# A change to a kernel

A Trainium2 kernel in raw Bass. Each change is traced through the code before it is run; then its result is given, and at the end why.

## The inputs

From the reference program:

~~~python
kernel_name = 'mk_lm_tower_d1_tok_ids1024_r4_60df3b'
~~~

The reference program's inputs, by name, type and shape:

~~~text
x: int32 [1, 2048]
L0_tok_emb_table: float32 [8000, 256]
L0_tok_Wq: float32 [6, 8, 32, 256]
L0_tok_Wk: float32 [6, 8, 32, 256]
L0_tok_Wv: float32 [6, 8, 32, 256]
L0_tok_Wo: float32 [6, 256, 256]
L0_tok_ff_w1: float32 [6, 1024, 256]
L0_tok_ff_b1: float32 [6, 1024]
L0_tok_ff_w2: float32 [6, 256, 1024]
L0_tok_ff_b2: float32 [6, 256]
L0_tok_ln1_w: float32 [6, 256]
L0_tok_ln1_b: float32 [6, 256]
L0_tok_ln2_w: float32 [6, 256]
L0_tok_ln2_b: float32 [6, 256]
L0_attn_Wq: float32 [256, 1024]
L0_attn_Wk: float32 [256, 1024]
L0_attn_Wv: float32 [256, 1024]
L0_attn_Wo: float32 [1024, 256]
L0_attn_bo: float32 [256]
L0_attn_P: float32 [64, 64]
L0_ffn_sg: float32 [704, 256]
L0_ffn_su: float32 [704, 256]
L0_ffn_sd: float32 [256, 704]
L0_ffn_rg: float32 [7, 704, 256]
L0_ffn_ru: float32 [7, 704, 256]
L0_ffn_rd: float32 [7, 256, 704]
L0_ffn_wr: float32 [7, 256]
L0_ffn_rb: float32 [7]
~~~

## The kernel

This version passes the check below. Parts that the changes do not touch are left out, as marked.

~~~python
from contextlib import ExitStack
import numpy as np
import concourse.bass as bass
from concourse import mybir
F32 = mybir.dt.float32
F32R = mybir.dt.float32r
I32 = mybir.dt.int32
U32 = mybir.dt.uint32
ALU = mybir.AluOpType
ACT = mybir.ActivationFunctionType
AX = mybir.AxisListType
RMAX = bass.bass_isa.ReduceOp.max
ds = bass.ds
P = 128
T = 2048
NT = T // P
D = 256
KD = D // P
NL = 6
F = 1024
FC = F // P
GT = 4
NG = NT // GT
GN = GT * P
V = 8000
H = 16
DH = 64
HD = H * DH
NP = H // 2
HALF = HD // 2
HH = H // 2
PW = P + 2
# ... lines 33 to 41 left out
COLV = FC + 4 * KD
LN_EPS = 1e-5
EPS = 1e-4
DN = DH ** -0.25
LG = 4
def build(nc, d, out):
    ctx = ExitStack()
    with ctx:
        def sem(name):
# ... lines 51 to 56 stand in the diff
        y_tok = nc.dram_tensor("y_tok", (2 * T + ND, D), F32, kind="Internal").ap()
        sb = allocator(ctx)
# ... lines 59 to 64 stand in the diff
        lnsd = sb("lnsd", [P, GT])
        lnrs = sb("lnrs", [P, GT])
        wrT = sb("wrT", [P, KD, 8])
# ... lines 68 to 74 stand in the diff
        late = ExitStack()
        lb = allocator(late)
        w1h = lb("w1h", [P, KD, F], F32R)
        xT = lb("xT", [P, KD, GN])
        zT = lb("zT", [P, KD, GN])
        low = ExitStack()
        w1r = allocator(low)("w1r", [P, KD, F])
# ... lines 82 to 98 stand in the diff
        def rows(n):
# ... lines 100 to 108 stand in the diff
        phase = ExitStack()
        sb = allocator(phase)
        colv = sb("colv", [P, NL * COLV])
# ... lines 112 to 118 left out
        def low_part(name, shape):
            low = ExitStack()
            whole = allocator(low)(name + "r", shape)
            low.close()
            return whole, sb(name + "l", shape, F32R)
# ... lines 124 to 130 left out
        idf = sb("idf", [P, NT])
        neg = sb("neg", [P, NT])
        idu = sb("idu", [P, NT], I32)
# ... lines 134 to 139 stand in the diff
        ddk = sb("ddk", [P, NT * HD])
        vx.append(sb("vx1", [P, NP, PW]))
        phase.close()
        phase = ExitStack()
        sb = allocator(phase)
        ctxs = sb("ctxs", [P, NP, P])
        kcol = sb("kcol", [P, NP])
        kcb = sb("kcb", [P, NP, P])
        ctxT = sb("ctxT", [P, NP, P])
        kcum = sb("kcum", [P, HD])
        cmat = sb("cmat", [P, NP, D])
# ... lines 151 to 157 stand in the diff
        qr = sb("qr", [P, 2, HH])
        phase.close()
        both.close()
        sb = allocator(ctx)
# ... lines 162 to 201 left out
        yl = [hn, rT]
        cst, cst_ok, waited = sem("cst"), sem("cst_ok"), sem("waited")
        ids_in, ids_step, gathered = sem("ids_in"), sem("ids_step"), [sem(f"gathered{g}") for g in range(NG)]
        vec_in, rows_in, rows_ok, aw_in = sem("vec_in"), sem("rows_in"), sem("rows_ok"), sem("aw_in")
        mix_in, w1_in, w2_in = sem("mix_in"), sem("w1_in"), sem("w2_in")
        mm_done, mix_ok = sem("mm_done"), sem("mix_ok")
        xn_ok, tx_done, xt_ok = sem("xn_ok"), sem("tx_done"), sem("xt_ok")
        s_done, ln1_step, std1, an_ok = sem("s_done"), sem("ln1_step"), sem("std1"), sem("an_ok")
        ares_half, ares_ok = sem("ares_half"), sem("ares_ok")
# ... lines 211 to 221 stand in the diff
        z0_done, kset = sem("z0_done"), sem("kset")
        v_done, vx_ok, ke_ok, kp_ok, ctx_done = sem("v_done"), sem("vx_ok"), sem("ke_ok"), sem("kp_ok"), sem("ctx_done")
        ctxs_ok, ct_done, ct_ok, kc_done, kc_ok = sem("ctxs_ok"), sem("ct_done"), sem("ct_ok"), sem("kc_done"), sem("kc_ok")
        c_done, c_ok = sem("c_done"), sem("c_ok")
        q_done, qdd_done, qsq_ok, aq_step, qd_ok = sem("q_done"), sem("qdd_done"), sem("qsq_ok"), sem("aq_step"), sem("qd_ok")
        qe_ok, bq_step, qp_ok, tq_done, qT_ok = sem("qe_ok"), sem("bq_step"), sem("qp_ok"), sem("tq_done"), sem("qT_ok")
        o_done, h2_ok, bo_ok = sem("o_done"), sem("h2_ok"), sem("bo_ok")
        ln2p, ln2p_std, ln2p_ok = sem("ln2p"), sem("ln2p_std"), sem("ln2p_ok")
        rw_in, io_ok, rt_done, rT_ok, l_done = sem("rw_in"), sem("io_ok"), sem("rt_done"), sem("rT_ok"), sem("l_done")
        rt_step, pe_exp, hots_ok, cnt_done, slots_ok = sem("rt_step"), sem("pe_exp"), sem("hots_ok"), sem("cnt_done"), sem("slots_ok")
        zero_in, dump_in, scattered, ids_scattered = sem("zero_in"), sem("dump_in"), sem("scattered"), sem("ids_scattered")
        sa_in, sh_in, wall_in, pad_ok = sem("sa_in"), sem("sh_in"), sem("wall_in"), sem("pad_ok")
        xs_in = [sem(f"xs_in{i}") for i in range(2)]
        tu_done, xT1_ok, gu_done, sg_ok = sem("tu_done"), sem("xT1_ok"), sem("gu_done"), sem("sg_ok")
        h_ok, th_done, hhT_ok = sem("h_ok"), sem("th_done"), sem("hhT_ok")
        y_done, y_used = sem("y_done"), sem("y_used")
# ... lines 238 to 244 stand in the diff
        @block.sync
        def _(sp):
            sp.dma_start(ids[:], d["ids"]).then_inc(ids_in, 16)
# ... lines 248 to 257 left out
            sp.dma_start(wk[:], d["wqkv"][:, 1]).then_inc(aw_in, 16)
            sp.dma_start(wqkT[:], d["wqkT"]).then_inc(aw_in, 16)
            sp.dma_start(bp[:], d["bp"]).then_inc(aw_in, 16)
            sp.dma_start(wrT[:], d["wrT"]).then_inc(rw_in, 16)
            sp.dma_start(rb[:], d["rb"].partition_broadcast(P)).then_inc(rw_in, 16)
            with sp.Fori(0, NL - 1) as l:
                sp.wait_ge(mm_done, l + 1)
                sp.dma_start(mixw[:], d["mixw"][ds(l + 1, 1)].rearrange("o p a n -> (o p) a n")).then_inc(mix_in, 16)
                sp.wait_ge(h_done, l * (NG * FC) + NG * FC)
                sp.dma_start(w1r[:], d["w1T"][ds(l + 1, 1)].rearrange("o p a n -> (o p) a n")).then_inc(w1_in, 16)
# ... lines 268 to 278 stand in the diff
                        sp.wait_ge(ares_ok, NL * NG)
                        sp.wait_ge(ta2_ok, 2 * (NG - 1))
# ... lines 281 to 286 stand in the diff
                now = [kd_done, v_done, qdd_done][step]
                if step == 0:
                    for b in range(2):
                        sp.wait_ge(now, 2 * b + 2)
                        hnT_load(b, 2 + b)
                    sp.wait_ge(ta2_ok, 2 * NG)
                with sp.Fori(2 if step == 0 else 1, NT // 2) as i:
# ... lines 294 to 302 left out
            def xs_load(b, r):
                sp.dma_start(xs[b], slots_x[ds(r * P, P), :]).then_inc(xs_in[b], 16)
# ... lines 305 to 327 left out
        def _(pool):
# ... lines 329 to 358 left out
            def tower_output(g):
                hg = hres[:, g * GT * D:(g + 1) * GT * D].rearrange("p (t n) -> p t n", t=GT)
                pool.wait_ge(xn_ok, NL * NG + g + 1)
                pool.tensor_tensor(hg, xn[g][:], rowv[:, 0:1, :].to_broadcast([P, GT, D]), ALU.mult).then_inc(hres_half, 1)
                pool.wait_ge(hres_half, g + 1)
                pool.tensor_tensor(hg, hg, rowv[:, 1:2, :].to_broadcast([P, GT, D]), ALU.add).then_inc(hres_ok, 1)
            for u in range(NG):
                residual(NL - 1, (NL - 1) * NG + u, u % 2)
# ... lines 367 to 370 left out
            pool.wait_ge(ares_ok, NL * NG)
            pool.memset(zero[:], 0.0).then_inc(kset, 1)
            pool.wait_ge(xn_ok, (NL + 1) * NG)
            for b in range(2):
                pool.memset(vx[b][:, :, P:PW], 1.0).then_inc(kset, 1)
            pool.wait_ge(kset, 1)
            for i in range(NR):
                pool.dma_start(slots_x[i * P:(i + 1) * P, :], zero[:, 0:D]).then_inc(zero_in, 16)
# ... lines 379 to 386 stand in the diff
            pool.iota(ioui[:], [[1, NR]], base=0, channel_multiplier=0).then_inc(io_ok, 1)
            pool.wait_ge(io_ok, 1)
            pool.affine_select(out=tri[:], in_=ones[:], compare_op=ALU.is_gt, fill=0.0, base=0,
# ... lines 390 to 398 left out
            for k in range(2):
                for t in range(NT):
                    at = bass.IndirectOffsetOnAxis(ap=sloti[:, k * NT + t:k * NT + t + 1], axis=0)
                    pool.indirect_dma_start(out=slots_x, out_offset=at, in_=hn[:, t * D:(t + 1) * D], in_offset=None)\
                        .then_inc(scattered, 16)
            for j in range(2 * NT):
                at = bass.IndirectOffsetOnAxis(ap=sloti[:, j:j + 1], axis=0)
# ... lines 406 to 415 left out
        def _(pe):
            def mm_mix(l):
                pe.wait_ge(mix_in, l * 16 + 16)
                for ic in range(KD):
                    for jc in range(KD):
# ... lines 421 to 426 stand in the diff
                    for t in range(GT):
                        mm = pe.transpose(bank[c][:, t * P:(t + 1) * P], xn[g][:, t, c * P:(c + 1) * P], ident[:])
                mm.then_inc(tx_done, 1)
            def turn_a(n, b):
                pe.wait_ge(an_ok, n + 1)
                for c in range(KD):
                    for t in range(GT):
                        mm = pe.transpose(bank[c][:, t * P:(t + 1) * P], an[b][:, t, c * P:(c + 1) * P], ident[:])
                mm.then_inc(ta_done, 1)
            def turn_z(n):
                pe.wait_ge(zt_ok, n * 2 + 2)
                for t in range(GT):
                    for c in range(KD):
                        at = t % 2 * D + c * P
                        mm = pe.transpose(bank[t // 2][:, at:at + P], zT[:, c, t * P:(t + 1) * P], ident[:])
                    if t % 2:
                        mm.then_inc(tz_done, 1)
# ... lines 444 to 451 left out
            def split_product(dst, parts, first, last):
                (wh, wl), (xh, xl) = parts
                pe.matmul(dst, wh, xh, start=first, stop=False)
                pe.matmul(dst, wh, xl, start=False, stop=False)
                return pe.matmul(dst, wl, xh, start=False, stop=last)
# ... lines 457 to 477 left out
            def group(l, u, first, last):
                n = l * NG + u
                before = not first or u > 0
                ahead2 = not last or u + 2 < NG
                ahead1 = not last or u + 1 < NG
                widen(l, n)
                if u == 2 and not last:
                    pe.wait_ge(an_ok, n + 2)
                    mm_mix(l + 1)
                if before:
                    pe.wait_ge(s2_ok, n * 2)
# ... lines 489 to 494 stand in the diff
                    turn_a(n + 1, (u + 1) % 2)
                narrow(l, n, 1)
                if ahead2:
                    pe.wait_ge(an_ok, n + 2)
# ... lines 499 to 511 left out
            pe.wait_ge(an_ok, 1)
# ... lines 513 to 517 left out
            with pe.Fori(1, NL - 1) as l:
                for u in range(NG):
# ... lines 520 to 588 stand in the diff
                    for p in range(NP):
# ... lines 590 to 617 stand in the diff
                for p in range(4):
                    mm = pe.transpose(bank[4 + hf][:, p * P:(p + 1) * P], qp[hf][:, p * P:(p + 1) * P], ident[:])
                mm.then_inc(tq_done, 1)
            def attended(i, j):
                b, hf = j // 2 % 2, j % 2
                pe.wait_ge(qT_ok, i * 4 + (j + 1))
                if hf == 0:
                    pe.wait_ge(h2_ok, i * 2 + (j // 2 + 1))
                for p in range(4):
                    mm = pe.matmul(bank[6 + b][:, 0:D], qT[hf][:, p, :], cmat[:, hf * 4 + p, :],
# ... lines 628 to 635 stand in the diff
                    turn_features(0, j - 2)
            with pe.Fori(1, NT // 2) as i:
                for j in range(4):
                    query(i, j)
                    attended(i, j - 3)
                    turn_features(i, j - 2)
            def turn_r(p):
# ... lines 643 to 645 left out
                for j in range(4):
                    at = (2 * p + j // 2) * D + j % 2 * P
                    mm = pe.transpose(bank[p % 2][:, j * P:(j + 1) * P], hn[:, at:at + P], ident[:])
                mm.then_inc(rt_done, 1)
            last = NT // 2 - 1
            attended(last, 1)
            pe.wait_ge(qd_ok, 2 * NT - 1 + 2)
# ... lines 653 to 754 left out
        def _(act):
            def widened(l, n, chunks):
                for c in chunks:
                    act.wait_ge(h_done, n * FC + (c + 1))
                    alone(act)
                    for dst in (hTh, hTr):
                        ins = act.activation(dst[:, c, :], bank[4 + c % 2][:], ACT.Relu, bias=colv[:, ds(l * COLV + c, 1)])
                    ins.then_inc(h_evac, 1)
            def turned(done, n, dsts, l, at, ok):
                act.wait_ge(done, n + 1)
                alone(act)
                for dst in dsts:
                    for c in range(KD):
                        ins = act.activation(dst[:, c, :], bank[c][:], ACT.Identity,
                                             scale=colv[:, ds(l * COLV + (at + c), 1)],
                                             bias=colv[:, ds(l * COLV + (at + KD + c), 1)])
                ins.then_inc(ok, 1)
# ... lines 772 to 775 left out
            def high(w_in, l, whole, part, ok):
                act.wait_ge(w_in, l * 16 + 16)
                act.activation(part[:], whole[:], ACT.Copy).then_inc(ok, 1)
            def narrowed(n, half):
                act.wait_ge(z_done, n * 2 + (half + 1))
                act.activation(zT[:, half, :], bank[6 + half][:], ACT.Copy).then_inc(zt_ok, 1)
            def root(step, n, i, std):
                act.wait_ge(step, n * 3 + 2)
                act.activation(sd[i][:], mv[i][:, :, 1], ACT.Sqrt, bias=eps_t[:, 0:1]).then_inc(std, 1)
            def root_group(g):
# ... lines 786 to 791 stand in the diff
                if u == 0:
                    high(w2_in, l, w2r, w2h, w2h_ok)
# ... lines 794 to 799 stand in the diff
                    root(ln2_step, n - 1, 1, std2)
                narrowed(n, 0)
                if not last or u + 1 < NG:
                    turned_a(l, u, n, 1)
# ... lines 804 to 809 stand in the diff
                    high(w1_in, l + 1, w1r, w1h, w1h_ok)
                narrowed(n, 1)
# ... lines 812 to 820 left out
            with act.Fori(1, NL - 1) as l:
                for u in range(NG):
# ... lines 823 to 846 stand in the diff
                    act.wait_ge(dg_ok, i * 4 + (j + 1))
                    act.activation(sq[j % 2][:], bank[2 * (j % 2)][:], ACT.Square, scale=0.25).then_inc(sq_ok, 1)
            act.sem_inc(sq_ok, 2)
# ... lines 850 to 857 stand in the diff
            with act.Fori(0, NT // 2) as i:
                for b in range(2):
                    act.wait_ge(ctx_done, i * 2 + (b + 1))
                    alone(act)
                    act.activation(kp[b][:], ddk[:, ds(i * (2 * HD) + b * HD, HD)], ACT.Exp, bias=nmx[:, 0:1])\
                        .then_inc(ke_ok, 1)
                    for hf in range(2):
# ... lines 865 to 884 stand in the diff
                act.activation(qe[j % 2][:], qd[j % 2][:], ACT.Exp).then_inc(qe_ok, 1)
            def pair_root(i):
# ... lines 887 to 897 stand in the diff
                for j in range(4):
                    q_turned(i, j - 3)
                    if j == 3:
                        pair_root(i)
                    q_square(i, j)
                    q_exp(i, j - 1)
            def tokens_turned(p):
                act.wait_ge(rt_done, p + 1)
                act.activation(rT[:, p * 2 * D:(p + 1) * 2 * D], bank[p % 2][:], ACT.Copy).then_inc(rT_ok, 1)
            last = NT // 2 - 1
            q_turned(last, 1)
            q_exp(last, 3)
# ... lines 910 to 979 left out
        def _(dve):
# ... lines 981 to 995 left out
            def statistics(n, i, src, step):
                for t in range(GT):
                    ins = dve.bn_stats(stat[i][:, t, :], src(t))
# ... lines 999 to 1001 left out
                for t in range(GT):
                    ins = dve.bn_aggr(mv[i][:, t, :], stat[i][:, t, :])
                ins.then_inc(step, 1)
            def normalise(n, i, src, step, std, dst, ok):
# ... lines 1006 to 1008 left out
                for t in range(GT):
                    ins = dve.tensor_scalar(dst[:, t, :], src(t), mv[i][:, t, 0:1], rs[i][:, t:t + 1], ALU.subtract, ALU.mult)
# ... lines 1011 to 1020 left out
            def sum2(n, b):
                dve.wait_ge(xn_ok, n + NG)
                dve.wait_ge(ares_ok, n + 1)
                for half in range(2):
                    dve.wait_ge(tz_done, n * 2 + (half + 1))
                    dve.tensor_tensor(s2[:, 2 * half:2 * half + 2, :].rearrange("p a n -> p (a n)"), bank[half][:],
                                      ares[b][:, 2 * half:2 * half + 2, :].rearrange("p a n -> p (a n)"), ALU.add)\
                        .then_inc(s2_ok, 1)
            def norm2(n, g):
                dve.wait_ge(s2_ok, n * 2 + 2)
                statistics(n, 1, lambda t: s2[:, t, :], ln2_step)
                normalise(n, 1, lambda t: s2[:, t, :], ln2_step, std2, xn[g], xn_ok)
            def low(high_ok, value, whole, high_part, part, ok):
                dve.wait_ge(high_ok, value)
                dve.tensor_tensor(part, whole, high_part, ALU.subtract).then_inc(ok, 1)
            def low_h(n, chunks):
                for c in chunks:
                    low(h_evac, n * FC + (c + 1), hTr[:, c, :], hTh[:, c, :], hTl[:, c, :], h_split)
            def group(l, u, first, last):
                n = l * NG + u
                before = not first or u > 0
                ahead1 = not last or u + 1 < NG
# ... lines 1043 to 1046 left out
                low_h(n, range(0, 4))
                if u == 0:
                    low(w2h_ok, l + 1, w2r[:], w2h[:], w2l[:], w2_ok)
# ... lines 1050 to 1055 stand in the diff
                    norm2(n - 1, (u - 1) % NG)
                if ahead1:
                    low(at_evac, n + 2, aTr[:], aTh[:], aTl[:], at_ok)
                if u == NG - 1 and not last:
                    low(w1h_ok, l + 2, w1r[:], w1h[:], w1l[:], w1_ok)
# ... lines 1061 to 1066 left out
            low(w1h_ok, 1, w1r[:], w1h[:], w1l[:], w1_ok)
# ... lines 1068 to 1073 left out
            def norm_group(g):
                dve.wait_ge(hres_ok, g + 1)
                if g > 0:
                    dve.wait_ge(lnb_ok, g)
                for t in range(GT):
                    at = (g * GT + t) * D
                    ins = dve.bn_stats(lnst[:, t, :], hres[:, at:at + D])
                ins.then_inc(lnb_step, 1)
                dve.wait_ge(lnb_step, 3 * g + 1)
                for t in range(GT):
                    ins = dve.bn_aggr(lnm4[:, 2 * t:2 * t + 2], lnst[:, t, :])
                ins.then_inc(lnb_step, 1)
# ... lines 1086 to 1088 left out
                for t in range(GT):
                    at = slice((g * GT + t) * D, (g * GT + t + 1) * D)
                    ins = dve.tensor_scalar(hn[:, at], hres[:, at], lnm4[:, 2 * t:2 * t + 1], lnrs[:, t:t + 1],
                                            ALU.subtract, ALU.mult)
                ins.then_inc(lnb_ok, 1)
            for u in range(NG):
# ... lines 1095 to 1104 stand in the diff
            def spread(ap):
# ... lines 1106 to 1112 stand in the diff
                    dve.tensor_reduce(mxk[:, ds(i * 4 + j, 1)], bank[2 * hf + 1][:], AX.X, ALU.max)
                    dve.wait_ge(sq_ok, i * 4 + (j + 3))
                    dve.tensor_reduce(dg[hf][:], heads(sq[hf][:]), AX.X, ALU.add).then_inc(dg_ok, 1)
# ... lines 1116 to 1121 stand in the diff
            dve.tensor_scalar(nmx[:], mxa[:], -1.0, None, ALU.mult).then_inc(nmx_ok, 1)
            with dve.Fori(0, NT // 2) as i:
# ... lines 1124 to 1133 stand in the diff
                    dve.tensor_copy(ctxs[r, 3 * c:3 * c + np_, r], src[r, :, r]).then_inc(ctxs_ok, 1)
                dve.tensor_copy(kcol[:, 3 * c:3 * c + np_], src[:, :, P]).then_inc(ctxs_ok, 1)
            dve.wait_ge(ctxs_ok, 10)
            for k in range(2):
                dve.tensor_copy(kcb[:, 4 * k:4 * k + 4, :], kcol[:, 4 * k:4 * k + 4].unsqueeze(2).to_broadcast([P, 4, P]))\
# ... lines 1139 to 1145 stand in the diff
                dve.wait_ge(qdd_done, i * 4 + (j + 1))
                dve.tensor_reduce(qs[:, 0, :], heads(src[:]), AX.X, ALU.max)
                dve.wait_ge(qsq_ok, i * 4 + (j + 3))
                dve.tensor_reduce(qs[:, 1, :], heads(qsq[hf][:]), AX.X, ALU.add).then_inc(aq_step, 1)
                dve.wait_ge(aq_step, i * 8 + (2 * j + 1))
                dve.tensor_tensor(qs[:, 2, :], qs[:, 0, :], qs[:, 1, :], ALU.add).then_inc(aq_step, 1)
                dve.wait_ge(aq_step, i * 8 + (2 * j + 2))
# ... lines 1153 to 1163 stand in the diff
                dve.wait_ge(tq_done, i * 4 + (j + 1))
                dve.scalar_tensor_tensor(out=heads(qp[hf][:]), in0=heads(qe[hf][:]), scalar=EPS, in1=spread(qr[:, 1, :]),
                                         op0=ALU.add, op1=ALU.mult).then_inc(qp_ok, 1)
            def residual(i, b):
                dve.wait_ge(o_done, i * 2 + (b + 1))
                dve.tensor_tensor(hres[:, ds(i * (2 * D) + b * D, D)], bank[6 + b % 2][:, 0:D],
                                  hres[:, ds(i * (2 * D) + b * D, D)], ALU.add).then_inc(h2_ok, 1)
            def pair_stats(i, b):
                dve.wait_ge(h2_ok, i * 2 + (b + 1))
                alone(dve)
                dve.bn_stats(lnst[:, b, :], hres[:, ds(i * (2 * D) + (b - 2) * D, D)]).then_inc(ln2p, 1)
            def pair_aggr(i):
# ... lines 1176 to 1178 left out
                for b in range(2):
                    ins = dve.bn_aggr(lnm4[:, 2 * b:2 * b + 2], lnst[:, b, :])
                ins.then_inc(ln2p, 1)
            def pair_apply(i):
# ... lines 1183 to 1186 left out
                for b in range(2):
                    at = ds(i * (2 * D) + (b - 2) * D, D)
                    ins = dve.tensor_scalar(hn[:, at], hres[:, at], lnm4[:, 2 * b:2 * b + 1], lnrs[:, b:b + 1],
# ... lines 1190 to 1199 stand in the diff
                    features(0, j - 2)
            with dve.Fori(1, NT // 2) as i:
                for j in range(4):
# ... lines 1203 to 1211 left out
            last = NT // 2 - 1
# ... lines 1213 to 1250 left out
            for t in range(NT):
                ins = dve.max(top[:, t, :], pr[:, t, :])
# ... lines 1253 to 1255 left out
            for t in range(NT):
                ins = dve.max_index(idx[:, t, :], top[:, t, :], pr[:, t, :])
# ... lines 1258 to 1311 left out
            for t in range(NT):
                at = slice(t * D, (t + 1) * D)
# ... lines 1314 to 1320 left out
def kernel(**inputs):
# ... lines 1322 to 1327 left out
    wq = a["L0_tok_Wq"].reshape(NL, D, D)
# ... lines 1329 to 1367 left out
~~~

## The check

Each version is built for the chip and then run in the instruction-level simulator with its race detector on. The run must end, and the outputs must be finite and agree with the reference within bounds. A version can fail by a data race, a semaphore race, a deadlock, NaN or inf, wrong values, a read of memory that it has not written, or a refusal by the build. The simulator fills memory that was never written with NaN and refuses most reads of bytes that still belong to an earlier tile.

## Change 1, to the kernel above

~~~diff
--- before.py
+++ after.py
@@ -51,6 +51,11 @@
             return ctx.enter_context(nc.semaphore(name))
         def allocator(stack):
             return lambda name, shape, dt=F32: stack.enter_context(nc.sbuf_tensor(name, shape, dt))
+        def beneath(*specs):
+            stack = ExitStack()
+            made = [allocator(stack)(name, shape, F32R) for name, shape in specs]
+            stack.close()
+            return made if len(made) > 1 else made[0]
         bank = [ctx.enter_context(nc.psum_tensor(f"bank{i}", [P, 512], F32)) for i in range(8)]
         slots_x = nc.dram_tensor("slots_x", (NR * P, D), F32, kind="Internal").ap()
         slots_a = nc.dram_tensor("slots_a", (NR * P, 1), I32, kind="Internal").ap()
@@ -59,6 +64,7 @@
         ident = sb("ident", [P, P])
         eps_t = sb("eps_t", [P, 1])
         hres = sb("hres", [P, NT * D])
+        hnh = beneath(("hnh", [P, NT * D]))
         hn = sb("hn", [P, NT * D])
         lnst = sb("lnst", [P, GT, 6])
         lnm4 = sb("lnm4", [P, GT * 2])
@@ -68,7 +74,10 @@
         rb = sb("rb", [P, 8])
         both = ExitStack()
         sb = allocator(both)
+        wkl = beneath(("wkl", [P, KD, HD]))
+        wqh = beneath(("wqh", [P, KD, HD]))
         wk = sb("wk", [P, KD, HD])
+        wvh, wpqh = beneath(("wvh", [P, KD, HD]), ("wpqh", [P, KD, HD]))
         wqkT = sb("wqkT", [P, 2, NP, D])
         bp = sb("bp", [P, P])
         rowv = sb("rowv", [P, 3, D])
@@ -82,17 +91,23 @@
         low.close()
         w1l = lb("w1l", [P, KD, F], F32R)
         late.close()
+        wkh = beneath(("wkh", [P, KD, HD]))
+        wql = beneath(("wql", [P, KD, HD]))
         wq = sb("wq", [P, KD, HD])
         wo = sb("wo", [P, NP, D])
+        wvl = beneath(("wvl", [P, KD, HD]))
         wv = sb("wv", [P, KD, HD])
+        wpkl = beneath(("wpkl", [P, KD, HD]))
         early = sb("early", [P, 4 * KD * D])
         eye2 = early[:, 0:KD * D].rearrange("p (k n) -> p k n", k=KD)
         mixT = early[:, KD * D:2 * KD * D].rearrange("p (k n) -> p k n", k=KD)
         mixw = early[:, 2 * KD * D:4 * KD * D].rearrange("p (k n) -> p k n", k=4)
         wpk = early[:, 0:KD * HD].rearrange("p (k n) -> p k n", k=KD)
+        hnl = beneath(("hnl", [P, NT * D]))
         tokens_mem = sb("tokens_mem", [P, NT * D])
         xn = [tokens_mem[:, g * GT * D:(g + 1) * GT * D].rearrange("p (t n) -> p t n", t=GT) for g in range(NG)]
         hnT_all = tokens_mem
+        wpql, hth0, hth1, htl0, htl1 = beneath(("wpql", [P, KD, HD]), *((f"hnT{k}{i}", [P, KD, P]) for k in "hl" for i in range(2)))
         rows_mem = sb("rows_mem", [P, 3 * NL * D])
         ln1row = rows_mem[:].rearrange("p (a n) -> p a n", a=3)
         at = [0]
@@ -100,9 +115,11 @@
             at[0] += n
             return rows_mem[:, at[0] - n:at[0]]
         wpq = rows(KD * HD).rearrange("p (k n) -> p k n", k=KD)
-        hnT = [rows(KD * P).rearrange("p (k n) -> p k n", k=KD) for i in range(2)]
-        zero = rows(512)
+        hnTh, hnTl = [hth0, hth1], [htl0, htl1]
+        tile_mem = [rows(KD * P) for i in range(4)]
+        zero = rows(3 * PW)
         sq = [rows(HALF) for i in range(2)]
+        qt = sq
         dg = [rows(HH) for i in range(2)]
         mxk = rows(2 * NT)
         mx1, mxa, nmx = rows(1), rows(1), rows(1)
@@ -134,6 +151,7 @@
         phase.close()
         phase = ExitStack()
         sb = allocator(phase)
+        wpkh = beneath(("wpkh", [P, KD, HD]))
         kp = [sb(f"kp{i}", [P, HD]) for i in range(2)]
         vx = [sb("vx0", [P, NP, PW])]
         sb("gap", [P, 288])
@@ -151,7 +169,7 @@
         qsq = [sb(f"qsq{i}", [P, HALF]) for i in range(2)]
         qd = [sb(f"qd{i}", [P, HALF]) for i in range(2)]
         qe = [sb(f"qe{i}", [P, HALF]) for i in range(2)]
-        qt = sb("qt", [P, HALF])
+        ekc = sb("ekc", [P, 2 * HH])
         qp = [sb(f"qp{i}", [P, HALF]) for i in range(2)]
         qT = [sb(f"qT{i}", [P, 4, P]) for i in range(2)]
         qs = sb("qs", [P, 4, HH])
@@ -211,11 +229,15 @@
         w1h_ok, w1_ok, w2h_ok, w2_ok = sem("w1h_ok"), sem("w1_ok"), sem("w2h_ok"), sem("w2_ok")
         ta_done, at_evac, at_ok = sem("ta_done"), sem("at_evac"), sem("at_ok")
         h_done, h_evac, h_split = sem("h_done"), sem("h_evac"), sem("h_split")
-        zt_ok, tz_done, late_in = sem("zt_ok"), sem("tz_done"), sem("late_in")
+        zt_ok, tz_done = sem("zt_ok"), sem("tz_done")
         z_done, s2_ok, ln2_step, std2 = sem("z_done"), sem("s2_ok"), sem("ln2_step"), sem("std2")
         hres_half, hres_ok = sem("hres_half"), sem("hres_ok")
         lnb_step, lnb_std, lnb_ok = sem("lnb_step"), sem("lnb_std"), sem("lnb_ok")
-        wp_done, wp_ok, ta2_done, ta2_ok = sem("wp_done"), sem("wp_ok"), sem("ta2_done"), sem("ta2_ok")
+        wv_in, wo_in, wq_in, kc2_ok = sem("wv_in"), sem("wo_in"), sem("wq_in"), sem("kc2_ok")
+        wkh_ok, wkl_ok, wvh_ok, wvl_ok = sem("wkh_ok"), sem("wkl_ok"), sem("wvh_ok"), sem("wvl_ok")
+        wqh_ok, wql_ok, wpql_ok, qt_ok = sem("wqh_ok"), sem("wql_ok"), sem("wpql_ok"), sem("qt_ok")
+        wp_done, wp_evac, wpkl_ok = sem("wp_done"), sem("wp_evac"), sem("wpkl_ok")
+        ta2_done, ta2_evac, ta2_ok = sem("ta2_done"), sem("ta2_evac"), sem("ta2_ok")
         hnT_in = [sem(f"hnT_in{i}") for i in range(2)]
         k_done, kd_done, sq_ok, dg_ok, ddk_ok = sem("k_done"), sem("kd_done"), sem("sq_ok"), sem("dg_ok"), sem("ddk_ok")
         mx_step, mxa_ok, nmx_ok = sem("mx_step"), sem("mxa_ok"), sem("nmx_ok")
@@ -238,7 +260,11 @@
         y_out = [sem(f"y_out{i}") for i in range(2)]
         y_in = [sem(f"y_in{g}") for g in range(NT // LG)]
         f_step, yo_ok, o_out = sem("f_step"), sem("yo_ok"), sem("o_out")
+        cbank = [6, 7, 3]
+        cmat_bank = [6, 7, 4, 5]
         gub, thb, yb, xb, cb = [bank[0], bank[1], bank[4], bank[5]], [bank[2], bank[3]], bank[6], bank[7], bank[7]
+        def normed_bank(i):
+            return bank[(2 if i < 2 * (NG - 1) else 6) + i % 2]
         block = ctx.enter_context(nc.Block())
         def alone(eng):
             eng.sem_inc(waited, 1)
@@ -268,11 +294,11 @@
                 sp.wait_ge(z_done, l * (2 * NG) + 2 * NG)
                 sp.dma_start(w2r[:], d["w2T"][ds(l + 1, 1)].rearrange("o p a n -> (o p) a n")).then_inc(w2_in, 16)
             sp.wait_ge(tz_done, NL * NG * 2)
-            sp.dma_start(wv[:], d["wqkv"][:, 2]).then_inc(late_in, 16)
-            sp.dma_start(wq[:], d["wqkv"][:, 0]).then_inc(late_in, 16)
-            sp.dma_start(wo[:], d["wo"]).then_inc(late_in, 16)
+            sp.dma_start(wv[:], d["wqkv"][:, 2]).then_inc(wv_in, 16)
+            sp.dma_start(wo[:], d["wo"]).then_inc(wo_in, 16)
             def hnT_load(b, t):
-                sp.dma_start(hnT[b][:].rearrange("p a n -> p (a n)"), hnT_all[:, ds(t * D, D)]).then_inc(hnT_in[b], 16)
+                for part, whole in ((tile_mem[b], hn), (tile_mem[2 + b], hnT_all)):
+                    sp.dma_start(part, whole[:, ds(t * D, D)]).then_inc(hnT_in[b], 16)
             for step, (used, per) in enumerate([(None, 0), (kd_done, 2), (v_done, 2)]):
                 for b in range(2):
                     if step == 0:
@@ -281,6 +307,8 @@
                     else:
                         sp.wait_ge(used, per * (NT - 1 + b))
                     hnT_load(b, b)
+                if step == 1:
+                    sp.dma_start(wq[:], d["wqkv"][:, 0]).then_inc(wq_in, 16)
                 if step == 2:
                     sp.wait_ge(ctx_done, NT + 2)
                     sp.dma_start(wsh[:], d["we"][NE]).then_inc(sh_in, 16)
@@ -379,8 +407,21 @@
             pool.wait_ge(lnb_ok, NG)
             pool.tensor_tensor(hres[:].rearrange("p (t n) -> p t n", t=NT), hres[:].rearrange("p (t n) -> p t n", t=NT),
                                rowv[:, 2:3, :].to_broadcast([P, NT, D]), ALU.add).then_inc(bo_ok, 1)
+            pool.wait_ge(wp_evac, 8)
+            pool.tensor_tensor(wpql[:], wpq, wpqh[:], ALU.subtract).then_inc(wpql_ok, 1)
+            pool.wait_ge(wvh_ok, 1)
+            pool.tensor_tensor(wvl[:], wv[:], wvh[:], ALU.subtract).then_inc(wvl_ok, 1)
             pool.wait_ge(mx_step, 1)
             pool.partition_all_reduce(mxa[:], mx1[:], P, RMAX).then_inc(mxa_ok, 1)
+            pool.wait_ge(wqh_ok, 1)
+            pool.tensor_tensor(wql[:], wq[:], wqh[:], ALU.subtract).then_inc(wql_ok, 1)
+            pool.wait_ge(kc_ok, 2)
+            with pool.Fori(0, NT // 2) as i:
+                for j in range(4):
+                    pool.wait_ge(qe_ok, i * 4 + (j + 1))
+                    pool.wait_ge(qp_ok, i * 4 + (j + 1))
+                    pool.tensor_tensor(qt[j % 2], qe[j % 2][:], kcum[:, j % 2 * HALF:(j % 2 + 1) * HALF], ALU.mult)\
+                        .then_inc(qt_ok, 1)
             pool.wait_ge(h2_ok, NT + 2)
             pool.memset(ones[:], 1.0).then_inc(io_ok, 1)
             pool.iota(io8i[:], [[1, MU]], base=0, channel_multiplier=0).then_inc(io_ok, 1)
@@ -421,6 +462,18 @@
                         mm = pe.matmul(bank[2][:, ic * D:(ic + 1) * D], mixw[:, jc, ic * P:(ic + 1) * P],
                                        mixw[:, KD + jc, :], start=(jc == 0), stop=(jc == KD - 1))
                 mm.then_inc(mm_done, 1)
+            def turn_normed(i):
+                pe.wait_ge(lnb_ok, i // 2 + 1)
+                if i < 2:
+                    pe.wait_ge(an_ok, NL * NG)
+                elif i < 2 * (NG - 1):
+                    pe.wait_ge(ta2_evac, i - 1)
+                else:
+                    pe.wait_ge(wp_evac, 8)
+                for j in range(4):
+                    t, c = 2 * i + j // 2, j % 2
+                    mm = pe.transpose(normed_bank(i)[:, j * P:(j + 1) * P], hn[:, t * D + c * P:t * D + (c + 1) * P], ident[:])
+                mm.then_inc(ta2_done, 1)
             def turn_x(n, g):
                 pe.wait_ge(xn_ok, n + 1)
                 for c in range(KD):
@@ -489,6 +542,9 @@
                 if ahead2:
                     turn_x(n + 2, (u + 2) % NG)
                 narrow(l, n, 0)
+                if last and u == NG - 1:
+                    for i in range(2):
+                        turn_normed(i)
                 if ahead1:
                     if ahead2:
                         pe.wait_ge(xt_ok, n + 3)
@@ -520,69 +576,61 @@
                     group(l, u, False, False)
             for u in range(NG):
                 group(NL - 1, u, False, True)
+            for i in range(2, 2 * (NG - 1)):
+                turn_normed(i)
             pe.wait_ge(aw_in, 48)
             pe.wait_ge(h_evac, NL * NG * FC)
-            def turn_normed(i):
-                pe.wait_ge(lnb_ok, i // 2 + 1)
-                if i >= 2:
-                    pe.wait_ge(ta2_ok, i - 1)
-                for j in range(4):
-                    t, c = 2 * i + j // 2, j % 2
-                    mm = pe.transpose(bank[4 + i % 2][:, j * P:(j + 1) * P], hn[:, t * D + c * P:t * D + (c + 1) * P], ident[:])
-                mm.then_inc(ta2_done, 1)
-            for i in range(2 * (NG - 1)):
-                turn_normed(i)
-            pe.wait_ge(s2_ok, NL * NG * 2)
-            pe.wait_ge(an_ok, NL * NG)
             i = 0
             for w in (1, 0):
                 for ic in range(KD):
                     for hf in range(2):
                         if i >= 4:
-                            pe.wait_ge(wp_ok, i - 3)
+                            pe.wait_ge(wp_evac, i - 3)
                         for q in range(4):
-                            mm = pe.matmul(bank[i % 4][:, q * P:(q + 1) * P], wqkT[:, w, hf * 4 + q, ic * P:(ic + 1) * P],
+                            mm = pe.matmul(bank[4 + i % 4][:, q * P:(q + 1) * P], wqkT[:, w, hf * 4 + q, ic * P:(ic + 1) * P],
                                            bp[:], start=True, stop=True)
                         mm.then_inc(wp_done, 1)
                         i += 1
             def project(b, dst, w, hf, done):
+                wh, wl = (x[:, :, hf * HALF:(hf + 1) * HALF] for x in w)
                 for kc in range(KD):
-                    mm = pe.matmul(bank[dst][:], hnT[b][:, kc, :], w[:, kc, hf * HALF:(hf + 1) * HALF],
-                                   start=(kc == 0), stop=(kc == KD - 1))
+                    mm = split_product(bank[dst][:], ((hnTh[b][:, kc, :], hnTl[b][:, kc, :]), (wh[:, kc, :], wl[:, kc, :])),
+                                       kc == 0, kc == KD - 1)
                 mm.then_inc(done, 1)
-            pe.wait_ge(wp_ok, 8)
+            pe.wait_ge(wkl_ok, 1)
+            pe.wait_ge(wpkl_ok, 1)
+            pe.wait_ge(s2_ok, NL * NG * 2)
+            pe.wait_ge(ta2_evac, 2 * (NG - 1))
             def key_pair(i):
                 for b in range(2):
-                    pe.wait_ge(hnT_in[b], i * 16 + 16)
+                    pe.wait_ge(hnT_in[b], i * 32 + 32)
                     for hf in range(2):
                         w = i * 4 + (2 * b + hf)
                         pe.wait_ge(sq_ok, w + 1)
-                        project(b, 2 * hf, wk, hf, k_done)
+                        project(b, 2 * hf, (wkh, wkl), hf, k_done)
                         pe.wait_ge(ddk_ok, w + 1)
-                        project(b, 2 * hf + 1, wpk, hf, kd_done)
+                        project(b, 2 * hf + 1, (wpkh, wpkl), hf, kd_done)
             key_pair(0)
             for i in (2 * NG - 2, 2 * NG - 1):
                 turn_normed(i)
             with pe.Fori(1, NT // 2) as i:
                 key_pair(i)
-            pe.wait_ge(s2_ok, NL * NG * 2)
-            pe.wait_ge(late_in, 48)
             pe.sem_inc(ctx_done, 2)
             pe.sem_inc(tq_done, 2)
-            cbank = [6, 7, 0]
-            pe.wait_ge(ta2_ok, 2 * NG)
+            pe.wait_ge(ta2_evac, 2 * NG)
             pe.wait_ge(kset, 3)
-            pe.wait_ge(sq_ok, 2 * NT + 2)
+            pe.wait_ge(wvl_ok, 1)
+            pe.wait_ge(ddk_ok, 2 * NT + 2)
             for c in range(3):
                 mm = pe.matmul(bank[cbank[c]][:, 0:3 * PW], zero[:, 0:P], zero[:, 0:3 * PW], start=True, stop=False,
                                skip_group_check=True)
             mm.then_inc(z0_done, 1)
             with pe.Fori(0, NT // 2) as i:
                 for b in range(2):
-                    pe.wait_ge(hnT_in[b], i * 16 + 16 * (NT // 2 + 1))
+                    pe.wait_ge(hnT_in[b], i * 32 + 32 * (NT // 2 + 1))
                     for hf in range(2):
                         pe.wait_ge(vx_ok, i * 4 + (2 * b + hf + 1))
-                        project(b, 4 + hf, wv, hf, v_done)
+                        project(b, 4 + hf, (wvh, wvl), hf, v_done)
                 for b in range(2):
                     pe.wait_ge(kp_ok, i * 2 + (b + 1))
                     pe.wait_ge(vx_ok, i * 4 + (2 * b + 4))
@@ -590,28 +638,14 @@
                         mm = pe.matmul(bank[cbank[p // 3]][:, (p % 3) * PW:(p % 3 + 1) * PW], kp[b][:, p * P:(p + 1) * P],
                                        vx[b][:, p, :], start=False, stop=False, skip_group_check=True)
                     mm.then_inc(ctx_done, 1)
-            pe.wait_ge(ctxs_ok, 12)
-            for p in range(NP):
-                mm = pe.transpose(bank[1 + p // 4][:, (p % 4) * P:(p % 4 + 1) * P], ctxs[:, p, :], ident[:])
-            mm.then_inc(ct_done, 1)
-            for p in range(NP):
-                mm = pe.matmul(bank[3 + p // 4][:, (p % 4) * P:(p % 4 + 1) * P], kcb[:, p, :], ident[:], start=True, stop=True)
-            mm.then_inc(kc_done, 1)
-            pe.wait_ge(ct_ok, 2)
-            for p in range(NP):
-                mm = pe.matmul(bank[(5 + p // 2) % 8][:, (p % 2) * D:(p % 2 + 1) * D], ctxT[:, p, :], wo[:, p, :],
-                               start=True, stop=True)
-            mm.then_inc(c_done, 1)
-            pe.wait_ge(c_ok, 4)
-            pe.wait_ge(kc_ok, 2)
             def query(i, j):
                 b, hf, w = j // 2 % 2, j % 2, i * 4 + j
                 if hf == 0:
-                    pe.wait_ge(hnT_in[b], i * 16 + 16 * (NT + 1 + j // 4))
+                    pe.wait_ge(hnT_in[b], i * 32 + 32 * (NT + 1 + j // 4))
                 pe.wait_ge(qsq_ok, w + 1)
-                project(b, 2 * hf, wq, hf, q_done)
+                project(b, 2 * hf, (wqh, wql), hf, q_done)
                 pe.wait_ge(qd_ok, w + 1)
-                project(b, 2 * hf + 1, wpq, hf, qdd_done)
+                project(b, 2 * hf + 1, (wpqh, wpql), hf, qdd_done)
             def turn_features(i, j):
                 hf = j % 2
                 pe.wait_ge(qp_ok, i * 4 + (j + 3))
@@ -628,8 +662,32 @@
                                    start=(hf == 0 and p == 0), stop=(hf == 1 and p == 3))
                 if hf == 1:
                     mm.then_inc(o_done, 1)
+            pe.wait_ge(wql_ok, 1)
+            pe.wait_ge(wpql_ok, 1)
+            pe.wait_ge(wo_in, 16)
+            query(0, 0)
+            pe.wait_ge(ctxs_ok, 12)
+            for p in range(NP):
+                mm = pe.transpose(bank[4 + p // 4][:, (p % 4) * P:(p % 4 + 1) * P], ctxs[:, p, :], ident[:])
+            mm.then_inc(ct_done, 1)
+            for p in range(NP):
+                mm = pe.matmul(bank[2 + p // 4][:, (p % 4) * P:(p % 4 + 1) * P], kcb[:, p, :], ident[:], start=True, stop=True)
+            mm.then_inc(kc_done, 1)
+            for p in range(NP):
+                if p == 4:
+                    pe.wait_ge(ct_ok, 2)
+                elif p == 0:
+                    pe.wait_ge(ct_ok, 1)
+                mm = pe.matmul(bank[cmat_bank[p // 2]][:, (p % 2) * D:(p % 2 + 1) * D], ctxT[:, p, :], wo[:, p, :],
+                               start=True, stop=True)
+                if p % 2:
+                    mm.then_inc(c_done, 1)
+            pe.wait_ge(kc_ok, 2)
             for j in range(4):
-                query(0, j)
+                if j > 0:
+                    query(0, j)
+                if j == 2:
+                    pe.wait_ge(c_ok, 4)
                 if j == 3:
                     attended(0, 0)
                 if j >= 2:
@@ -786,6 +844,12 @@
                 act.wait_ge(lnb_step, 3 * g + 2)
                 act.activation(lnsd[:], lnm4[:].rearrange("p (t k) -> p t k", k=2)[:, :, 1], ACT.Sqrt,
                                bias=eps_t[:, 0:1]).then_inc(lnb_std, 1)
+            def normed_turned(i):
+                act.wait_ge(ta2_done, i + 1)
+                act.wait_ge(hres_ok, i // 2 + 1)
+                for dst in (hnh, hnT_all):
+                    ins = act.activation(dst[:, i * 512:(i + 1) * 512], normed_bank(i)[:], ACT.Copy)
+                ins.then_inc(ta2_evac, 1)
             def group(l, u, first, last):
                 n = l * NG + u
                 widened(l, n, range(0, 4))
@@ -794,6 +858,9 @@
                 if not last or u + 1 < NG:
                     root(ln1_step, n + 1, 0, std1)
                 widened(l, n, range(4, FC))
+                if last and u == NG - 1:
+                    act.wait_ge(aw_in, 48)
+                    act.activation(wkh[:], wk[:], ACT.Copy).then_inc(wkh_ok, 1)
                 if not last or u + 2 < NG:
                     turned_x(l, u, n, 2)
                 if not first or u > 0:
@@ -804,6 +871,8 @@
                 if last and u == 2:
                     root_group(0)
                 if last and u == 3:
+                    normed_turned(0)
+                    normed_turned(1)
                     root_group(1)
                     root_group(2)
                 if u == NG - 1 and not last:
@@ -823,24 +892,25 @@
                     group(l, u, False, False)
             for u in range(NG):
                 group(NL - 1, u, False, True)
-            def normed_turned(i):
-                act.wait_ge(ta2_done, i + 1)
-                act.wait_ge(hres_ok, i // 2 + 1)
-                act.activation(hnT_all[:, i * 512:(i + 1) * 512], bank[4 + i % 2][:], ACT.Copy).then_inc(ta2_ok, 1)
-            for i in range(2 * (NG - 1)):
+            for i in (2, 3):
                 normed_turned(i)
             root(ln2_step, NL * NG - 1, 1, std2)
+            for i in range(4, 2 * (NG - 1)):
+                normed_turned(i)
             act.wait_ge(mix_ok, NL)
             act.wait_ge(ares_ok, NL * NG)
+            act.wait_ge(xn_ok, (NL + 1) * NG)
             i = 0
-            for w in (wpk, wpq):
+            for high_part, whole in ((wpkh, wpk), (wpqh, wpq)):
                 for ic in range(KD):
                     for hf in range(2):
                         act.wait_ge(wp_done, i + 1)
-                        act.activation(w[:, ic, hf * HALF:(hf + 1) * HALF], bank[i % 4][:], ACT.Copy, scale=DN)\
-                            .then_inc(wp_ok, 1)
+                        for w in (high_part, whole):
+                            ins = act.activation(w[:, ic, hf * HALF:(hf + 1) * HALF], bank[4 + i % 4][:], ACT.Copy, scale=DN)
+                        ins.then_inc(wp_evac, 1)
                         i += 1
-            root_group(NG - 1)
+                if high_part is wpkh:
+                    root_group(NG - 1)
             def key_squares(i):
                 for j in range(4):
                     act.wait_ge(k_done, i * 4 + (j + 1))
@@ -850,8 +920,16 @@
             key_squares(0)
             for i in (2 * NG - 2, 2 * NG - 1):
                 normed_turned(i)
+            act.wait_ge(wv_in, 16)
+            act.activation(wvh[:], wv[:], ACT.Copy).then_inc(wvh_ok, 1)
             with act.Fori(1, NT // 2) as i:
                 key_squares(i)
+            def q_square(i, j):
+                act.wait_ge(q_done, i * 4 + (j + 1))
+                act.activation(qsq[j % 2][:], bank[2 * (j % 2)][:], ACT.Square, scale=0.25).then_inc(qsq_ok, 1)
+            act.wait_ge(kd_done, 2 * NT)
+            act.wait_ge(wq_in, 16)
+            act.activation(wqh[:], wq[:], ACT.Copy).then_inc(wqh_ok, 1)
             act.sem_inc(vx_ok, 2)
             act.wait_ge(nmx_ok, 1)
             act.wait_ge(kset, 3)
@@ -865,20 +943,19 @@
                         act.wait_ge(v_done, i * 4 + (2 * b + hf + 1))
                         act.activation(vx[b][:, 4 * hf:4 * hf + 4, 0:P], bank[4 + hf][:].rearrange("p (a n) -> p a n", a=4),
                                        ACT.Copy).then_inc(vx_ok, 1)
+            act.sem_inc(qsq_ok, 2)
+            q_square(0, 0)
             act.wait_ge(ct_done, 1)
             for k in range(2):
-                act.activation(ctxT[:, 4 * k:4 * k + 4, :].rearrange("p a n -> p (a n)"), bank[1 + k][:], ACT.Copy)\
+                act.activation(ctxT[:, 4 * k:4 * k + 4, :].rearrange("p a n -> p (a n)"), bank[4 + k][:], ACT.Copy)\
                     .then_inc(ct_ok, 1)
-            act.wait_ge(c_done, 1)
             for k in range(4):
-                act.activation(cmat[:, 2 * k:2 * k + 2, :].rearrange("p a n -> p (a n)"), bank[(5 + k) % 8][:], ACT.Copy)\
+                act.wait_ge(c_done, k + 1)
+                act.activation(cmat[:, 2 * k:2 * k + 2, :].rearrange("p a n -> p (a n)"), bank[cmat_bank[k]][:], ACT.Copy)\
                     .then_inc(c_ok, 1)
             def q_turned(i, j):
                 act.wait_ge(tq_done, i * 4 + (j + 3))
                 act.activation(qT[j % 2][:].rearrange("p a n -> p (a n)"), bank[4 + j % 2][:], ACT.Copy).then_inc(qT_ok, 1)
-            def q_square(i, j):
-                act.wait_ge(q_done, i * 4 + (j + 1))
-                act.activation(qsq[j % 2][:], bank[2 * (j % 2)][:], ACT.Square, scale=0.25).then_inc(qsq_ok, 1)
             def q_exp(i, j):
                 act.wait_ge(qd_ok, i * 4 + (j + 3))
                 act.wait_ge(qp_ok, i * 4 + (j + 1))
@@ -887,11 +964,11 @@
                 act.wait_ge(ln2p, i * 4 - 1)
                 act.activation(lnsd[:, 0:2], lnm4[:, 0:4].rearrange("p (t k) -> p t k", k=2)[:, :, 1], ACT.Sqrt,
                                bias=eps_t[:, 0:1]).then_inc(ln2p_std, 1)
-            act.sem_inc(qsq_ok, 2)
             for j in range(4):
                 if j == 3:
                     q_turned(0, 0)
-                q_square(0, j)
+                if j > 0:
+                    q_square(0, j)
                 if j >= 1:
                     q_exp(0, j - 1)
             with act.Fori(1, NT // 2) as i:
@@ -1050,6 +1127,8 @@
                 if ahead1:
                     norm1(n + 1, (u + 1) % 2)
                 low_h(n, range(4, FC))
+                if last and u == NG - 1:
+                    low(wkh_ok, 1, wk[:], wkh[:], wkl[:], wkl_ok)
                 if u == 2 and not last:
                     mixed(l + 1)
                 if before:
@@ -1095,10 +1174,18 @@
                 group(NL - 1, u, False, True)
                 if u == 2:
                     norm_group(0)
+            def low_normed(i):
+                at = slice(i * 512, (i + 1) * 512)
+                low(ta2_evac, i + 1, hnT_all[:, at], hnh[:, at], hnl[:, at], ta2_ok)
+            low_normed(0)
+            low_normed(1)
             norm_group(1)
             norm_group(2)
             sum2(NL * NG - 1, (NG - 1) % 2)
             norm2(NL * NG - 1, NG - 1)
+            for i in range(2, 2 * (NG - 1)):
+                low_normed(i)
+            low(wp_evac, 4, wpk, wpkh[:], wpkl[:], wpkl_ok)
             norm_group(NG - 1)
             def heads(ap):
                 return ap.rearrange("p (h n) -> p h n", n=DH)
@@ -1106,7 +1193,7 @@
                 return ap.unsqueeze(2).to_broadcast([P, HH, DH])
             dve.sem_inc(dg_ok, 2)
             dve.sem_inc(ddk_ok, 2)
-            with dve.Fori(0, NT // 2) as i:
+            def key_exponents(i):
                 for j in range(4):
                     hf = j % 2
                     dve.wait_ge(kd_done, i * 4 + (j + 1))
@@ -1116,6 +1203,11 @@
                     dve.wait_ge(dg_ok, i * 4 + (j + 3))
                     dve.tensor_tensor(heads(ddk[:, ds(i * (4 * HALF) + j * HALF, HALF)]), heads(bank[2 * hf + 1][:]),
                                       spread(dg[hf][:]), ALU.subtract).then_inc(ddk_ok, 1)
+            key_exponents(0)
+            for i in (2 * NG - 2, 2 * NG - 1):
+                low_normed(i)
+            with dve.Fori(1, NT // 2) as i:
+                key_exponents(i)
             dve.wait_ge(ddk_ok, 2 * NT + 2)
             dve.tensor_reduce(mx1[:], mxk[:], AX.X, ALU.max).then_inc(mx_step, 1)
             dve.wait_ge(mxa_ok, 1)
@@ -1124,10 +1216,11 @@
                 for b in range(2):
                     dve.wait_ge(ke_ok, i * 2 + (b + 1))
                     dve.tensor_scalar(kp[b][:], kp[b][:], EPS, None, ALU.add).then_inc(kp_ok, 1)
+            dve.sem_inc(qd_ok, 2)
             dve.wait_ge(ctx_done, NT + 2)
             dve.memset(ctxs[:], 0.0).then_inc(ctxs_ok, 1)
             dve.wait_ge(ctxs_ok, 1)
-            for c, (bk, np_) in enumerate([(6, 3), (7, 3), (0, 2)]):
+            for c, (bk, np_) in enumerate(zip(cbank, (3, 3, 2))):
                 src = bank[bk][:, 0:np_ * PW].rearrange("p (a n) -> p a n", n=PW)
                 for k in range(2):
                     r = slice(k * DH, (k + 1) * DH)
@@ -1139,7 +1232,11 @@
                     .then_inc(ctxs_ok, 1)
             dve.wait_ge(kc_done, 1)
             for k in range(2):
-                dve.tensor_copy(kcum[:, k * HALF:(k + 1) * HALF], bank[3 + k][:]).then_inc(kc_ok, 1)
+                dve.tensor_copy(kcum[:, k * HALF:(k + 1) * HALF], bank[2 + k][:]).then_inc(kc_ok, 1)
+            dve.wait_ge(kc_ok, 2)
+            dve.tensor_reduce(ekc[:], heads(kcum[:]), AX.X, ALU.add).then_inc(kc2_ok, 1)
+            dve.wait_ge(kc2_ok, 1)
+            dve.tensor_scalar(ekc[:], ekc[:], EPS, None, ALU.mult).then_inc(kc2_ok, 1)
             def exponents(i, j):
                 hf = j % 2
                 src = bank[2 * hf + 1]
@@ -1153,11 +1250,10 @@
                 dve.tensor_tensor(heads(qd[hf][:]), heads(src[:]), spread(qs[:, 2, :]), ALU.subtract).then_inc(qd_ok, 1)
             def features(i, j):
                 hf = j % 2
-                dve.wait_ge(qe_ok, i * 4 + (j + 1))
-                dve.scalar_tensor_tensor(out=qt[:], in0=qe[hf][:], scalar=EPS, in1=kcum[:, hf * HALF:(hf + 1) * HALF],
-                                         op0=ALU.add, op1=ALU.mult).then_inc(bq_step, 1)
+                dve.wait_ge(qt_ok, i * 4 + (j + 1))
+                dve.tensor_reduce(qr[:, 0, :], heads(qt[hf]), AX.X, ALU.add).then_inc(bq_step, 1)
                 dve.wait_ge(bq_step, i * 12 + (3 * j + 1))
-                dve.tensor_reduce(qr[:, 0, :], heads(qt[:]), AX.X, ALU.add).then_inc(bq_step, 1)
+                dve.tensor_tensor(qr[:, 0, :], qr[:, 0, :], ekc[:, hf * HH:(hf + 1) * HH], ALU.add).then_inc(bq_step, 1)
                 dve.wait_ge(bq_step, i * 12 + (3 * j + 2))
                 dve.reciprocal(qr[:, 1, :], qr[:, 0, :]).then_inc(bq_step, 1)
                 dve.wait_ge(bq_step, i * 12 + (3 * j + 3))
@@ -1190,10 +1286,10 @@
                                             ALU.subtract, ALU.mult)
                 ins.then_inc(ln2p_ok, 1)
             dve.sem_inc(ln2p_ok, 1)
-            dve.sem_inc(qd_ok, 2)
             dve.sem_inc(qp_ok, 2)
             dve.sem_inc(h2_ok, 2)
             dve.wait_ge(bo_ok, 1)
+            dve.wait_ge(kc2_ok, 2)
             for j in range(1, 4):
                 exponents(0, j - 1)
                 if j >= 2:
~~~

### Trace

1. Hunks in order.
- `beneath` allocates F32R names and closes their stack, so the next tensor takes the same bytes.
- `hnh` lies under `hn`; `wkl` and `wqh` under `wk`; `wvh`, `wpqh` under `wqkT`; `wkh`, `wql` under `wq`; `wvl` under `wv`; `wpkl` under `early`; `hnl` under `tokens_mem`; `wpql` and four `hnT` tiles under `rows_mem`; `wpkh` under `kp`.
- `rows`: four `tile_mem`, a `zero` of 390, `qt = sq`. New `ekc`.
- Semaphores are split or added; `cbank` is [6,7,3], `cmat_bank` [6,7,4,5], `normed_bank` 2/3 then 6/7.
- SP: late loads are split, `hnT_load` is two DMAs, `wq` loads in step 1.
- Pool: three subtractions and the `qt` loop.
- PE: `turn_normed` is earlier, products are split, `query(0, 0)` precedes the context transposes.
- ACT: high parts, `wp_evac`, moved squares. DVE: low parts, `ekc`, new `features`.

2. Does `rows_mem` hold the new list? It has 3*6*256 = 4608 floats. 2048 + 4*256 + 390 + 1024 + 16 + 32 + 3 = 4537. It fits unless the left-out lines take more than 71. `wpql` fills 0..2047, then `hnTh0`, `hnTh1`, `hnTl0`, `hnTl1` at 256 each, the order of `tile_mem[0..3]`. The `*(... for k in "hl" for i in range(2))` order agrees.

3. Do `hnh` and `hn` collide? PE transposes i read `hn` columns 512i..512i+511, then give `ta2_done` = i+1. ACT waits for that and writes the same columns. `norm_group` writes other columns. `hnT_all` columns 512i are `xn[i//2]`, last read by `tower_output`, closed by `act.wait_ge(hres_ok, i // 2 + 1)`. DVE then subtracts in place after `ta2_evac` i+1. SP needs `ta2_ok` 6, then 8 before tile 4 and on.

4. Later `pair_apply` writes `hn` tiles 2i-2 and 2i-1 while SP copies query tiles from `hn`. Those tiles were copied before their query; `h2_ok` follows `o_done`, which follows the PE wait on `hnT_in`. The order holds.

5. `hnT_in` arithmetic: two DMAs give 32 per tile, and each buffer gets 8 tiles a step. Key trip 0 waits 32, trip 7 waits 256; value trip 0 waits 288, trip 7 512; query trip 0 waits 544. The next load of a buffer follows use of the old one, so every wait is for the full total in flight. The DMA page's warning about shared in-flight counts is met.

6. Deadlock in the last tower group? PE `turn_normed(0)` at u=3 needs `lnb_ok` 1 and `an_ok` 24. DVE gives both before its u=3 group: `norm1(n + 1)` at u=2, then `norm_group(0)`. ACT takes `narrowed(n, 0)`, evacuates 0 and 1, then `root_group(1)`. DVE `low_normed(0)`, `low_normed(1)` precede `norm_group(1)`, so no cycle. `turn_normed(2)` needs `ta2_evac` 1 and `lnb_ok` 2. ACT then does 2 and 3, the last `root`, and 4 and 5; DVE passes `norm_group(2)`, `norm2`, then `low_normed(2)` on. `xn_ok` 28 needs that `root`, not 4 and 5. ACT gives `wp_evac` 4 before `root_group(NG - 1)`, and DVE takes them in the same order.

7. Banks 2, 3 at `turn_normed(0)`: the mix and `s` products there are read up to `an_ok` 24, which PE awaits. The reader lines are left out. Weight products use banks 4..7, after `h_evac` 192; banks 6, 7 were evacuated to `zT`. Pairs 6 and 7 use banks 6, 7 after `wp_evac` 8. Keys use 0..3 after `s2_ok` 48 and `ta2_evac` 6.

8. Weight overlays. `wkh` takes the bytes of `w1h` (2048 floats each); ACT writes after all eight `h_done` of group 23, so the widen products are finished. `wpqh` lies on `wqkT[:, 1]`; ACT writes it at `wp_done` 5, when all w=1 products are done. `wvh` lies on `wqkT[:, 0]`, written after `wp_done` 8. `wpkh` spans the first 2048 floats of the tower phase; `xn_ok` 28 covers DVE, `ares_ok` covers Pool, `wp_done` covers PE. `kp` overwrites it only after ACT saw `kd_done` 32.

9. `wq` is loaded over `wkh` after SP saw `kd_done` 30 and 32. `wqh` over `wkl` waits for `kd_done` 32 and `wq_in` 16. Pool's `wql`, `wvl` and `wpql` follow their high parts' semaphores. Pool touches only SBUF here, so its PSUM ban is kept.

10. Is anything later laid on `wk` or `wqkT` while `wqh`, `wpqh` are live? `both.close()` frees them and the tensors of the left-out lines follow. SP loads `wsh` after `ctx_done` 18, during the queries. SP has already seen `v_done` 32, so the extra wait suggests bytes used by `vx1` or the tail of `ddk`, but the address is not printed. The suspicion stays open.

11. Context phase. PE waits for `ddk_ok` 34 = 2 + 32; that implies `dg_ok`, `sq_ok`, so banks 0..3 are read out. Bank 3 is then zeroed and accumulated, values use 4, 5. `zero[:, 0:3 * PW]` is exactly 390. A 390-column output is 1560 bytes, within one bank.

12. `query(0, 0)` uses banks 0, 1, with `qsq_ok` 1 from ACT after the value loop and `qd_ok` 1 from DVE's moved `sem_inc`. It cannot wait on itself. `ctxs_ok` reaches 1 + 9 + 2 = 12, which frees 3, 6, 7. Transposes go to 4, 5 (`vx_ok` 34 seen). Key sums go to 2, 3. C products 0..3 go to 6, 7 with `ct_ok` 1; p=4 awaits `ct_ok` 2 and writes 4, 5. ACT reads each after `c_done` k+1. `query(0, 1)` awaits `kc_ok` 2 first. The features transpose into 4 and attention into 6 come after `c_ok` 4.

13. `qsq[0]` lies at floats 6152 on of the phase, inside `ddk`, now written early. Its readers were ACT's own `Exp` instructions, and the PE chain has awaited `kp_ok`. `ctxT` on `vx0` awaits `ct_done`.

14. `qt`: Pool trip w waits `qe_ok` w+1 and `qp_ok` w+1; with the seed 2, the latter means features w-2 finished. So `qt[j%2]` is free. DVE reads after `qt_ok` w+1. `qe` is overwritten only after `qp_ok`, after Pool's read. `bq_step` still rises by three. Sum of (qe + EPS)·kcum equals sum qe·kcum plus EPS·sum kcum; `ekc` is [P,16], sliced by 8, awaited by `kc2_ok` 2. Values agree.

15. Split operands: stationary `hnTh`/`hnTl`, moving `wh`/`wl`, three products per kc, start only at kc 0. All are F32R names; the DMA uses F32 on both sides, so no cast is asked of SP. ACT writes the F32R high parts.

16. Weighing: no printed line gives a fault. The riskiest access is ACT's `hnh` write over `hn`, closed by `act.wait_ge(ta2_done, i + 1)`; the open risk is the unseen address of `wsh` against `wqh`. The forecast is a pass.

Verdict before the run: it passes the check (chance of passing: 77 in 100).

### Result

The version read memory that it had not written, or went out of bounds.

~~~text
RuntimeError: Attempt to read data for sbuf tensor hn (id: 10) accessed memory that's potentially conflicting with
  - hnh (line 53, 
~~~

## Why change 1 failed

Another version passed the same check. Against the failing version:

~~~diff
--- before.py
+++ after.py
@@ -116,7 +116,7 @@
             return rows_mem[:, at[0] - n:at[0]]
         wpq = rows(KD * HD).rearrange("p (k n) -> p k n", k=KD)
         hnTh, hnTl = [hth0, hth1], [htl0, htl1]
-        tile_mem = [rows(KD * P) for i in range(4)]
+        rows(4 * KD * P)
         zero = rows(3 * PW)
         sq = [rows(HALF) for i in range(2)]
         qt = sq
@@ -297,8 +297,9 @@
             sp.dma_start(wv[:], d["wqkv"][:, 2]).then_inc(wv_in, 16)
             sp.dma_start(wo[:], d["wo"]).then_inc(wo_in, 16)
             def hnT_load(b, t):
-                for part, whole in ((tile_mem[b], hn), (tile_mem[2 + b], hnT_all)):
-                    sp.dma_start(part, whole[:, ds(t * D, D)]).then_inc(hnT_in[b], 16)
+                for part, whole in ((hnTh, hnh), (hnTl, hnl)):
+                    sp.dma_start(part[b][:].rearrange("p a n -> p (a n)").bitcast(F32), whole[:, ds(t * D, D)].bitcast(F32))\
+                        .then_inc(hnT_in[b], 16)
             for step, (used, per) in enumerate([(None, 0), (kd_done, 2), (v_done, 2)]):
                 for b in range(2):
                     if step == 0:
~~~

ACT's `normed_turned` writes `hnh`, the tensor `beneath` placed on the bytes of `hn`. DVE's `low_normed` then writes `hnl` over `hnT_all` and raises `ta2_ok`. SP's `hnT_load` waits for that, but copies from `((tile_mem[b], hn), (tile_mem[2 + b], hnT_all))`. The first copy names `hn` where the bytes now belong to `hnh`. The rule is the check's refusal of bytes that belong to an earlier tile, and the message names exactly this pair. It does not name the instruction, but the passing version settles it: the PE reads of `hn` stay, and the only read of `hn` that it removes is SP's load.

The repair's load reads `hnh` and `hnl` and writes `hnTh` and `hnTl`, with `bitcast(F32)` on both sides. That also removes two further mismatches, not run: `hnT_all` against `hnl`, and `rows_mem` written by SP where PE reads `hnTh`. The DMA page says a float32r destination always casts and a cast needs GpSimd, hence the bitcasts. `rows(4 * KD * P)` only keeps the space.

Only the checker objects: the addresses, bytes and waits are the same in both versions. The repair corrects the ownership by name and moves no different data.

The trace in hindsight. Step 3 is where it went wrong. It asked whether `hnh` and `hn` collide, ordered PE's read before ACT's write, and ended with SP's waits on `ta2_ok`, without asking which name SP reads after them. `hnT_load` says `hn`, while ACT's `for dst in (hnh, hnT_all)` had made `hnh` the last writer. The stated check refuses that however well the waits order it.

Step 2 saw `tile_mem[0..3]` match `hnTh0` to `hnTl1` by offset and took equal addresses as enough; writer and reader again had different names. Step 3 also called the subtraction "in place", though `low_normed` writes `hnl`, not `hnT_all`. Step 15 noticed that the DMA is F32 on both sides and closed on the cast alone. Step 4 even wrote that SP copies query tiles from `hn`, and checked only their order against `pair_apply`. Step 16 said that no printed line gives a fault, though the copy line in `hnT_load` is printed, and named `act.wait_ge(ta2_done, i + 1)` as closing the riskiest access, which covers only the read before the write. The counts in steps 2, 5 and 13 hold on recount.

To carry over. When a change lays one named tensor over another's bytes, follow each later read, DMA copies included, and check that it uses the name of the last writer; matching offsets and correct waits do not satisfy this check.
